# A change to a kernel

A Trainium2 kernel in raw Bass. Each change is traced through the code before it is run; then its result is given, and at the end why.

## The inputs

From the reference program:

~~~python
kernel_name = 'mk_xattn_ffn_d1_seqx_r4_f50d2b'
~~~

The reference program's inputs, by name, type and shape:

~~~text
x: float32 [8, 256, 512]
ctx_2048: float32 [8, 256, 512]
mask_Bx1x2048_fk1: float32 [8, 1, 512]
L0_xattn_Wq: float32 [256, 256]
L0_xattn_bq: float32 [256]
L0_xattn_Wk: float32 [256, 256]
L0_xattn_bk: float32 [256]
L0_xattn_Wv: float32 [256, 256]
L0_xattn_bv: float32 [256]
L0_ffn_gate_w: float32 [8, 512]
L0_ffn_w1: float32 [8, 704, 512]
L0_ffn_w2: float32 [8, 512, 352]
~~~

## The kernel

This version passes the check below. Parts that the changes do not touch are left out, as marked.

~~~python
from contextlib import ExitStack
import numpy as np
import concourse.bass as bass
from concourse import mybir
F32 = mybir.dt.float32
BF16 = mybir.dt.bfloat16
U32 = mybir.dt.uint32
I32 = mybir.dt.int32
ALU = mybir.AluOpType
ACT = mybir.ActivationFunctionType
X = mybir.AxisListType.X
B, C, T = 8, 256, 512
H, D = 16, 16
P = 128
UNITS = B * C // P
UH = P // D
NEG = 1.0e6
SCALE = 1.0 / float(np.sqrt(D))
EPS = 1e-5
E, I = 8, 352
TOKENS = B * C
CAP = TOKENS + P
ROW = T + 2
NT = 52
EARLY = 8
PAIRS = [(0, 0), (0, 1), (0, 2), (1, 0), (1, 1), (2, 0)]
RUNS = [(0, 3, 0), (3, 2, 1), (5, 1, 2)]
BIAS_ROW = D * len(PAIRS)
MAX_ROW = BIAS_ROW + 1
GROUP = 32
RAW_ROWS = BIAS_ROW + 1
ALL_ROWS = MAX_ROW + 3
W1N, W2N = 4 * 2 * I, 3 * T
WN = W1N + W2N
OFFSET, EXPERT, ROWS = range(3)
WRING = 3
ICHUNKS = [(0, 128), (128, 128), (256, 96)]
FIRST, LAST = -5, UNITS + 2
CHUNKS = 6
NPAIR = 16
# ... lines 41 to 47 stand in the diff
NSC = 3
def has(n):
    return 0 <= n < UNITS
def half(n):
    return n % 2
def batch(n):
    return n // 2
def parity(n):
    return (n // 2) % 2
def rows(n):
    return slice(n * P, n * P + P)
class Count:
    def __init__(self, sem, events, step=1):
        self.sem, self.step, self.no = sem, step, {}
        if callable(events):
            events = [(n, name) for n in range(FIRST, LAST + 1) for name in events(n)]
        for event in events:
            self.no[event] = len(self.no) + 1
    def at(self, n, name=None, back=0):
        no = self.no.get((n, name) if name is not None else n)
        return None if no is None or no <= back else (no - back) * self.step
    def total(self):
        return self.step * len(self.no)
FRONT = [[(0, m) for m in range(12, NPAIR)] + [(1, m) for m in range(NPAIR)],
         [(2, m) for m in range(NPAIR)] + [(3, m) for m in range(LEAD)]]
ALL = 2
def pairs_of(n, s):
    at = 3 * s if s < 4 else 2 * s + 4
    return FRONT[n][at:at + (3 if s < 4 else 2)]
def pair_of(n, i):
    m = LEAD + i
    return (n + 1, m) if m < NPAIR else (n + 2, m - NPAIR)
def maxima_of(n, s):
    front = {(0, 1): (0, 1), (0, 4): (1, 0), (1, 1): (1, 1), (1, 6): (2, ALL)}
    return [front[n, s]] if (n, s) in front else []
def heads_of(g):
    return slice(0, UH) if g == ALL else slice(4 * g, 4 * g + 4)
def front_events(n):
    ev = []
    for s in range(8):
# ... lines 88 to 97 left out
        ev += [(n, ("maxT", *part)) for part in maxima_of(n, s)]
# ... lines 99 to 101 left out
def tile_events(n):
    if 0 <= n < len(FRONT):
        return front_events(n)
    ahead = {"v": 1, "q": 3, "k": 3, "xT": -2, "logits": -2, "ranks": -2, "maxT": 1}
    ev = []
    for name in STEADY:
        if name == "xT" and n == TAIL:
            ev.append((n, "early"))
        if name == "maxT":
            if has(n + 1):
                ev.append((n, ("maxT", n + 1, ALL)))
# ... lines 113 to 115 left out
        elif has(pair_of(n, name)[0]):
            ev.append((n, ("max", *pair_of(n, name))))
# ... lines 118 to 120 left out
FIRST_TILES = ([(-3, "q"), (-3, "k"), (-2, "q"), (-2, "k")] + [(-1, ("max", 0, m)) for m in range(8)]
               + [(-1, "v"), (-1, ("maxT", 0, 0))] + [(-1, ("max", 0, m)) for m in range(8, 12)])
TILES = FIRST_TILES + [tile for n in range(LAST + 1) for tile in tile_events(n)]
MAXIMA = [(n, name[1:]) for n, name in TILES if name[0] == "maxT"]
TILE_NO = {tile: i for i, tile in enumerate(TILES)}
TAIL_NO = TILE_NO[TAIL, "early"]
# ... lines 127 to 170 left out
def attention(nc, load_expert, x, ctxt, mask, maskc, maskd, wq, wk, wv, bq, bk, bv, gate, ident, ut, iotas,
# ... lines 172 to 174 left out
    with st:
        def sb(name, shape, dt=F32):
            return st.enter_context(nc.sbuf_tensor(name, shape, dt))
        def sem(name):
            return st.enter_context(nc.semaphore(name))
# ... lines 180 to 226 left out
        before = sb("before", [P, E], BF16)
# ... lines 228 to 253 left out
        metay = sb("metay", [P, 2, 1])
        ids = sb("ids", [P, 2, 1], U32)
        xtp, atp, dp = tiles[0][:, 1, :], sc[2][:, :], pvb[:, :]
        gp = [tiles[1][:, 0, :], sc[0][:, :]]
        up = [tiles[1][:, 1, :], sc[1][:, :]]
        io_in = sem("io_in")
        mask_in = sem("mask_in")
        wq_in = sem("wq_in")
        wk_in = sem("wk_in")
        const_loaded = sem("const_loaded")
        const_made = sem("const_made")
        mask_made = sem("mask_made")
        mf_kept = sem("mf_kept")
        qf_in = sem("qf_in")
        mrow_kept = sem("mrow_kept")
        ones_made = sem("ones_made")
        padded = sem("padded")
        plan_made = sem("plan_made")
        pad_in = [sem(f"pad_in{e}") for e in range(E)]
        pads_in = sem("pads_in")
        passed = sem("passed")
        experts_in = sem("experts_in")
        xl_in = [sem(f"xl_in{k}") for k in range(2)]
        xt_ready, xt_made = sem("xt_ready"), sem("xt_made")
        copied = sem("copied")
        gate_done, up_done = sem("gate_done"), sem("up_done")
        silu_done, act_done = sem("silu_done"), sem("act_done")
        at_ready, at_made = sem("at_ready"), sem("at_made")
        down_done, y_made, y_added, noted = sem("down_done"), sem("y_made"), sem("y_added"), sem("noted")
        def of(ahead, *names):
            return lambda n: list(names) if has(n + ahead) else []
        ready = Count(sem("tile_ready"), TILES)
        drained = Count(sem("tile_drained"), [t for t in TILES if t[1] != "xT"])
        xt_out = Count(sem("xt_out"), of(-2, "xT"))
        scored = Count(sem("scored"), step_events)
        exped = Count(sem("exped"), step_events)
        pved = Count(sem("pved"), of(0, *range(8)))
        pv_out = Count(sem("pv_out"), of(0, 0, 1))
        pv_kept = [Count(sem(f"pv_kept{g}"), of(0, "g"), 16) for g in range(2)]
        x_in = [Count(sem(f"x_in{h}"), lambda n, h=h: ["x"] if has(n + 5) and half(n + 5) == h else [], 16)
# ... lines 294 to 300 stand in the diff
        stacked = [Count(sem(f"stacked{g}"), of(2 - g, "g"), 32) for g in range(2)]
        vmade = Count(sem("vmade"), of(1, "v"))
        maxsplit = Count(sem("maxsplit"), [(*part, i) for _, part in MAXIMA for i in range(3)])
        maxrows = Count(sem("maxrows"), [part for _, part in MAXIMA], 48)
        den_in = Count(sem("den_in"), of(-1, "d"), 16)
        rec_made = Count(sem("rec_made"), of(-1, "r", "m"))
        rec_kept = Count(sem("rec_kept"), of(-1, "k"), 16)
        post_in = Count(sem("post_in"), of(-1, "p"), 32)
        rb_in = Count(sem("rb_in"), of(-1, "rb"), 16)
        post = Count(sem("post"), of(-1, "mul", "x1"))
        x1_kept = Count(sem("x1_kept"), of(-2, "x"), 16)
        stats2 = Count(sem("stats2"), of(-2, "s", "a"))
        rstd2 = Count(sem("rstd2"), of(-2, "eps", "pow"))
        normed2 = Count(sem("normed2"), of(-2, "n"))
        twin = Count(sem("twin"), of(-2, "t"))
        choice = Count(sem("choice"), of(-2, "v8", "i8f", "sel", "selb"))
        gate_exp = Count(sem("gate_exp"), of(-2, "e"))
        place = Count(sem("place"), of(-2, "p0", "pos"))
        summed = Count(sem("summed"), of(-3, "s"))
        weight = Count(sem("weight"), of(-3, "t", "ex1", "w0", "w1"))
        routed = Count(sem("routed"), of(-3, 0, 1), 16)
        block = st.enter_context(nc.Block())
        early = ((io[:, :], iotas, io_in),
                 (wq_s[:, :, :], wq.rearrange("(c p) o -> p c o", p=P), wq_in),
                 (bqk[:, 0, :], bq, wq_in),
                 (wk_s[:, :, :], wk.rearrange("(c p) o -> p c o", p=P), wk_in),
                 (bqk[:, 1, :], bk, wk_in),
                 (mall, mask, mask_in))
        const = ((idf[:, :], ident),
                 (wv_s[:, :, :], wv.rearrange("(c p) o -> p c o", p=P)),
                 (bv_s[:, :], bv.rearrange("(o c) -> o c", o=1).broadcast_to([P, C])),
                 (mc[:, :, :], maskc),
                 (utf[:, :], ut),
                 (gate_s[:, :, :], gate.rearrange("(c p) e -> p c e", p=P)),
                 (md[:, :, :], maskd))
        CONST = 16 * len(const)
        MADE = 10
        def entry(eng, row, n, top):
            return eng.value_load(tab[0:1, row, bass.ds(n, 1)], min_val=0, max_val=top)
        def pairs(eng):
# ... lines 341 to 356 left out
        def _(sp):
# ... lines 358 to 429 left out
            def keep_maxima(w, g):
                heads = heads_of(g)
                n = 32 if g == ALL else 16
# ... lines 433 to 439 left out
            def unit(u):
# ... lines 441 to 463 left out
                if u == TAIL:
# ... lines 465 to 482 left out
                if u and has(u + 1):
                    keep_maxima(u + 1, ALL)
# ... lines 485 to 553 left out
        def _(pool):
# ... lines 555 to 558 left out
                pool.wait_ge(ones_made, 2 * h + 2)
            def values_out(u):
                w = u + 1
                pool.wait_ge(const_loaded, CONST)
                pool.wait_ge(drained.sem, drained.at(u, "v"))
                if (due := pved.at(u - 1, 7)) is not None:
                    pool.wait_ge(pved.sem, due)
                pool.tensor_tensor(vp[half(w)][:, :, :, 0:D],
                                   vt[:, :, :].rearrange("p c (h d) -> p c h d", d=D),
                                   mc[:, batch(w), :].rearrange("p (c a b) -> p c a b", a=1, b=1)
                                   .broadcast_to([P, 4, UH, D]), ALU.mult).then_inc(vmade.sem, 1)
            def scatter(u):
                v = u - 3
                pool.wait_ge(const_made, MADE)
                pool.wait_ge(ready.sem, ready.at(u - 1, "count" if u == LAST else "ranks"))
                pool.tensor_tensor(before[:, :], before[:, :], selb[:, :], ALU.add).then_inc(summed.sem, 1)
                pool.tensor_copy(xa[:, half(v), :, T + 1:T + 2],
                                 io[:, 88 + v:89 + v].rearrange("p (a o) -> p a o", a=1)
                                 .broadcast_to([P, 2, 1])).then_inc(weight.sem, 1)
                pool.wait_ge(gate_exp.sem, gate_exp.at(u - 1, "e"))
                pool.tensor_scalar(ex1[:, :], ex[:, :], 1.0, None, ALU.add).then_inc(weight.sem, 1)
                pool.wait_ge(weight.sem, weight.at(u, "ex1"))
                pool.tensor_tensor(xa[:, half(v), 0, T:T + 1], ex1[:, :], io[:, 2:3], ALU.pow
                                   ).then_inc(weight.sem, 1)
                pool.wait_ge(weight.sem, weight.at(u, "w0"))
                pool.tensor_tensor(xa[:, half(v), 1, T:T + 1], xa[:, half(v), 0, T:T + 1], ex[:, :],
                                   ALU.mult).then_inc(weight.sem, 1)
                pool.wait_ge(weight.sem, weight.at(u, "w1"))
                pool.wait_ge(place.sem, place.at(u - 1, "pos"))
                pool.wait_ge(normed2.sem, normed2.at(u - 1, "n"))
                pool.wait_ge(twin.sem, twin.at(u - 1, "t"))
                if (due := routed.at(u - 1, 1)) is not None:
                    pool.wait_ge(routed.sem, due)
                for j in range(2):
                    pool.indirect_dma_start(
                        routed_d, bass.IndirectOffsetOnAxis(ap=pos[:, half(v), j:j + 1], axis=0),
                        xa[:, half(v), j, :], None).then_inc(routed.sem, 16)
            def batch_rstd(u):
                at = ln[:, half(u + 5), :]
                pool.wait_ge(stats.sem, stats.at(u, "a"))
# ... lines 599 to 608 stand in the diff
                pool.wait_ge(rstd2.sem, rstd2.at(u, "eps"))
                pool.tensor_tensor(l2[:, 8:9], l2[:, 9:10], io[:, 1:2], ALU.pow).then_inc(rstd2.sem, 1)
            def part(u, side):
                w = u + 3 - side
                src = qkf[:, half(w), side, :]
                done = split[side]
                at = u - side
                pool.wait_ge(drained.sem, drained.at(at, "qk"[side]))
                if (due := split_kept[side].at(u - 1, "k")) is not None:
                    pool.wait_ge(split_kept[side].sem, due)
                pool.tensor_scalar(parts[:, side, 0, :], src, 1.0, None, ALU.mult).then_inc(done.sem, 1)
                pool.wait_ge(done.sem, done.at(u, 0))
                pool.tensor_tensor(rest[:, side, :], src, parts[:, side, 0, :], ALU.subtract
                                   ).then_inc(done.sem, 1)
                pool.wait_ge(done.sem, done.at(u, 1))
                pool.tensor_scalar(parts[:, side, 1, :], rest[:, side, :], 1.0, None, ALU.mult
                                   ).then_inc(done.sem, 1)
                pool.wait_ge(done.sem, done.at(u, 2))
                pool.tensor_tensor(parts[:, side, 2, :], rest[:, side, :], parts[:, side, 1, :],
                                   ALU.subtract).then_inc(done.sem, 1)
            def residual(u):
                v = u - 1
                pool.wait_ge(post_in.sem, post_in.at(u, "p"))
                pool.wait_ge(rb_in.sem, rb_in.at(u, "rb"))
                pool.tensor_tensor(att[:, :], num[:, :], rb[:, :], ALU.mult).then_inc(post.sem, 1)
                pool.wait_ge(post.sem, post.at(u, "mul"))
                if (due := x1_kept.at(u - 1, "x")) is not None:
                    pool.wait_ge(x1_kept.sem, due)
                if (due := normed2.at(u - 1, "n")) is not None:
                    pool.wait_ge(normed2.sem, due)
                pool.tensor_tensor(x1[:, half(v), :], att[:, :], xr[:, :], ALU.add).then_inc(post.sem, 1)
            ones_of(0)
            pool.wait_ge(io_in, 16)
            batch_rstd(-5)
            batch_rstd(-4)
            pool.wait_ge(normed.sem, normed.at(-4, "n"))
            ones_of(1)
            part(-3, 0)
            part(-2, 0)
            part(-1, 1)
# ... lines 649 to 682 left out
            pool.wait_ge(x1_kept.sem, x1_kept.at(TAIL - 1, "x"))
# ... lines 684 to 701 left out
        def _(act):
# ... lines 703 to 707 left out
            def transposed_out(u):
                act.wait_ge(ready.sem, ready.at(u, "xT"))
                if (due := drained.at(u - 1, "logits")) is not None:
                    act.wait_ge(drained.sem, due)
                nc.scalar.activation(xt[:, :, :], tiles[slot_no(u, "xT")][:, 0, :]
# ... lines 713 to 717 left out
            def normalize(u):
# ... lines 719 to 722 left out
                act.wait_ge(rstd.sem, rstd.at(u, "shift"))
# ... lines 724 to 762 left out
            product_out(TAIL, 1)
# ... lines 764 to 802 left out
        def _(dve):
# ... lines 804 to 816 left out
            def normalize(u):
# ... lines 818 to 821 left out
                dve.wait_ge(rstd.sem, rstd.at(u, "pow"))
                if (due := ready.at(w - 7 + half(w + 1), "q")) is not None:
                    dve.wait_ge(ready.sem, due)
                dve.tensor_scalar(xh[:, parity(w), half(w), :], xin[:, half(w), :], at[:, 6:7], at[:, 8:9],
                                  ALU.subtract, ALU.mult).then_inc(normed.sem, 1)
            def token_normalize(u):
                v = u - 2
                if not has(v):
                    return
                dve.wait_ge(rstd2.sem, rstd2.at(u, "pow"))
                if (due := routed.at(u - 1, 1)) is not None:
                    dve.wait_ge(routed.sem, due)
                dve.tensor_scalar(xa[:, half(v), 0, 0:T], x1[:, half(v), :], l2[:, 6:7], l2[:, 8:9],
                                  ALU.subtract, ALU.mult).then_inc(normed2.sem, 1)
            def token_stats(u, step):
                v = u - 2
                if not has(v):
                    return
                if step == 0:
                    dve.wait_ge(post.sem, post.at(u - 1, "x1"))
                    if (due := normed2.at(u - 1, "n")) is not None:
                        dve.wait_ge(normed2.sem, due)
                    dve.bn_stats(l2[:, 0:6], x1[:, half(v), :]).then_inc(stats2.sem, 1)
                if step == 1:
                    dve.wait_ge(stats2.sem, stats2.at(u, "s"))
                    dve.bn_aggr(l2[:, 6:8], l2[:, 0:6]).then_inc(stats2.sem, 1)
            def reciprocals(u, step):
                if not has(u - 1):
                    return
                if step == 0:
                    dve.wait_ge(den_in.sem, den_in.at(u, "d"))
                    dve.reciprocal(rec[:, 0, :], den[:, :]).then_inc(rec_made.sem, 1)
                if step == 1:
                    dve.wait_ge(rec_made.sem, rec_made.at(u, "r"))
                    if (due := rec_kept.at(u - 1, "k")) is not None:
                        dve.wait_ge(rec_kept.sem, due)
                    dve.tensor_tensor(rec[:, 1, :], rec[:, 0, :], md[:, batch(u - 1), :], ALU.mult
                                      ).then_inc(rec_made.sem, 1)
# ... lines 860 to 862 left out
            def maximum(u, w, j):
                if not has(w):
                    return
                t = tile_of(u, ("max", w, j))
                cols = mx[:, half(w), 2 * j:2 * j + 2]
                if w == 0 and j < 8:
                    at = 4 * (2 - 2 * (j % 2)) + j // 2
                    cols = mx[:, 0, at:at + 5:4]
                dve.tensor_reduce(cols, t[:, :, :], X, ALU.max, negate=True
                                  ).then_inc(drained.sem, 1)
            def split_maxima(u, w, g):
                if not has(w):
                    return
                n = 32 if g == ALL else 16
                t = tile_of(u, ("maxT", w, g))[0:n, 0, 0:P]
                no = MAXIMA.index((u, (w, g)))
                if no:
                    dve.wait_ge(maxrows.sem, maxrows.at(MAXIMA[no - 1][1]))
                dve.tensor_copy(mxt[0:n, 0, :], t).then_inc(maxsplit.sem, 1)
                dve.wait_ge(maxsplit.sem, maxsplit.at((w, g, 0)))
                dve.tensor_tensor(mxr[0:n, :], t, mxt[0:n, 0, :], ALU.subtract).then_inc(drained.sem, 1)
                dve.wait_ge(drained.sem, drained.at(u, ("maxT", w, g)))
                dve.tensor_copy(mxt[0:n, 1, :], mxr[0:n, :]).then_inc(maxsplit.sem, 1)
                dve.wait_ge(maxsplit.sem, maxsplit.at((w, g, 1)))
                dve.tensor_tensor(mxt[0:n, 2, :], mxr[0:n, :], mxt[0:n, 1, :], ALU.subtract
                                  ).then_inc(maxsplit.sem, 1)
            def choose(u, step):
                if not has(u - 2):
                    return
                if step == 1:
                    if (due := gate_exp.at(u - 1, "e")) is not None:
                        dve.wait_ge(gate_exp.sem, due)
                    dve.max(v8[:, :], tile_of(u, "logits")[:, 0, 0:E]).then_inc(choice.sem, 1)
                if step == 2:
                    dve.wait_ge(choice.sem, choice.at(u, "v8"))
                    dve.max_index(i8[:, :], v8[:, :], tile_of(u, "logits")[:, 0, 0:E]).then_inc(drained.sem, 1)
                if step == 3:
                    dve.wait_ge(drained.sem, drained.at(u, "logits"))
                    dve.tensor_copy(i8f[:, :], i8[:, :]).then_inc(choice.sem, 1)
                if step == 4:
                    dve.wait_ge(choice.sem, choice.at(u, "i8f"))
                    dve.tensor_tensor(sel[:, :, :], io[:, 8:16].rearrange("p (a e) -> p a e", a=1)
                                      .broadcast_to([P, 2, E]),
                                      i8f[:, 0:2].rearrange("p (j o) -> p j o", o=1).broadcast_to([P, 2, E]),
                                      ALU.is_equal).then_inc(choice.sem, 1)
                if step == 5:
                    dve.wait_ge(choice.sem, choice.at(u, "sel"))
                    if (due := summed.at(u, "s")) is not None:
                        dve.wait_ge(summed.sem, due)
                    dve.tensor_tensor(selb[:, :], sel[:, 0, :], sel[:, 1, :], ALU.add).then_inc(choice.sem, 1)
            def rows_of(u, step):
                v = u - 2
                if not has(v):
                    return
                if step == 0:
                    t = tile_of(u, "ranks")
                    for j in range(2):
                        dve.scalar_tensor_tensor(out=junk[:, j, :], in0=sel[:, j, :], scalar=1.0,
                                                 in1=t[:, 0, 0:E], op0=ALU.mult, op1=ALU.mult,
                                                 accum_out=posf[:, j:j + 1]
                                                 ).then_inc((place, drained)[j].sem, 1)
                if step == 1:
                    dve.wait_ge(place.sem, place.at(u, "p0"))
                    dve.wait_ge(drained.sem, drained.at(u, "ranks"))
                    if (due := routed.at(u - 1, 1)) is not None:
                        dve.wait_ge(routed.sem, due)
                    dve.tensor_copy(pos[:, half(v), :], posf[:, :]).then_inc(place.sem, 1)
            def projection_out(u, side):
                w = u + 3
                if not has(w):
                    return
                t = tile_of(u, "qk"[side])
                dve.wait_ge(ctx_in.sem, ctx_in.at(w - 3 - half(w), "c"))
                if (due := split[side].at(u - 2 + side, 1)) is not None:
                    dve.wait_ge(split[side].sem, due)
                dve.scalar_tensor_tensor(
                    out=qkf[:, half(w), side, :], in0=t[:, 0, :],
                    scalar=bqk[:, side, half(w):half(w) + 1], in1=mb[:, parity(w), :],
                    op0=ALU.add, op1=ALU.mult).then_inc(drained.sem, 1)
# ... lines 942 to 951 left out
            def first_unit():
                for m in (12, 13, 14):
                    maximum(0, 0, m)
                projection_out(-1, 1)
# ... lines 956 to 961 left out
                projection_out(-1, 0)
                split_maxima(0, 0, 1)
                for m in (2, 3, 4, 5, 6, 7):
                    maximum(0, 1, m)
                projection_out(0, 0)
                maximum(0, 1, 8)
                maximum(0, 1, 9)
                normalize(-1)
                split_maxima(0, 1, 0)
                maximum(0, 1, 10)
                maximum(0, 1, 11)
                batch_stats(0, 0)
                batch_stats(0, 1)
                for m in (12, 13, 14, 15):
                    maximum(0, 1, m)
                projection_out(0, 1)
            def second_unit():
                for m in (0, 1, 2):
                    maximum(1, 2, m)
                normalize(0)
                values_out(1)
                for m in (3, 4, 5):
                    maximum(1, 2, m)
                split_maxima(1, 1, 1)
                for m in (6, 7, 8, 9):
                    maximum(1, 2, m)
                reciprocals(1, 0)
                maximum(1, 2, 10)
                maximum(1, 2, 11)
                reciprocals(1, 1)
                projection_out(1, 0)
                maximum(1, 2, 12)
                maximum(1, 2, 13)
                maximum(1, 2, 14)
                batch_stats(1, 0)
                maximum(1, 2, 15)
                batch_stats(1, 1)
                maximum(1, 3, 0)
                maximum(1, 3, 1)
                split_maxima(1, 2, ALL)
                maximum(1, 3, 2)
                maximum(1, 3, 3)
                projection_out(1, 1)
            def unit(u):
                maximum(u, *pair_of(u, 0))
# ... lines 1007 to 1026 stand in the diff
                maximum(u, *pair_of(u, 10))
                choose(u, 0)
                choose(u, 1)
                choose(u, 2)
# ... lines 1031 to 1045 stand in the diff
            def do(ins):
                planned[0] += 1
                ins.then_inc(plan_made, 1)
                dve.wait_ge(plan_made, planned[0])
            FULL, NTF, SEG, SEG0, SEG1, T0 = range(6)
            num = io[0:1, 32:32 + NT]
            marks = [ge[:, i, :].rearrange("p (n e) -> p n e", e=E) for i in range(3)]
            CUM = sums[:, 2, E:2 * E]
            def plan_early():
                t = tile_of(TAIL, "early")
                dve.tensor_copy(f[:, T0, :], t[0:1, 0, 0:E]).then_inc(drained.sem, 1)
                dve.wait_ge(drained.sem, drained.at(TAIL, "early"))
                do(dve.tensor_copy(fi[:, 0, :], f[:, T0, :]))
                do(dve.tensor_scalar(fi[:, 1, :], fi[:, 0, :], 7, None, ALU.arith_shift_right))
                do(dve.tensor_copy(f[:, FULL, :], fi[:, 1, :]))
                do(dve.tensor_copy(fulls[:, 1:2], f[:, FULL, 0:1]))
                do(dve.tensor_tensor(fulls[:, 2:3], fulls[:, 1:2], f[:, FULL, 1:2], ALU.add))
                do(dve.tensor_tensor(fulls[:, 3:4], fulls[:, 2:3], f[:, FULL, 2:3], ALU.add))
                do(dve.tensor_scalar(fulls[:, 1:4], fulls[:, 1:4], float(EARLY), None, ALU.min))
                do(dve.tensor_tensor(taken[:, 0:3], fulls[:, 1:4], fulls[:, 0:3], ALU.subtract))
                do(dve.tensor_scalar(f[:, SEG1, 0:2], f[:, FULL, 0:2], -float(P), float(CAP), ALU.mult, ALU.add))
                ne = [1, EARLY, 3]
                g0, g1 = (m[:, 0:EARLY, 0:3] for m in marks[0:2])
                do(dve.tensor_copy(marks[2], num.rearrange("p (n o) -> p n o", o=1).broadcast_to([1, NT, E])))
                do(dve.tensor_tensor(g0, marks[2][:, 0:EARLY, 0:3], fulls[:, 1:4].rearrange("p (o e) -> p o e", o=1)
                                     .broadcast_to(ne), ALU.is_ge))
                do(dve.tensor_tensor(g1, g0, f[0:1, SEG1:SEG1 + 1, 0:3].broadcast_to(ne), ALU.mult))
                do(dve.tensor_reduce(tf[:, 0, 0:EARLY], g0, X, ALU.add))
                do(dve.tensor_reduce(tf[:, 1, 0:EARLY], g1, X, ALU.add))
                do(dve.tensor_scalar(tab[:, OFFSET, 0:EARLY], tf[:, 0, 0:EARLY], float(WRING - 1), float(WN),
                                     ALU.min, ALU.mult))
                do(dve.tensor_scalar(tf[:, 3, :], num, float(P), None, ALU.mult))
                do(dve.tensor_tensor(tf[:, 2, 0:EARLY], tf[:, 3, 0:EARLY], tf[:, 1, 0:EARLY], ALU.add))
                do(dve.tensor_scalar(tab[:, ROWS, 0:EARLY], tf[:, 2, 0:EARLY], float(E * CAP), None, ALU.min))
                do(dve.tensor_scalar(f[:, SEG0, :], taken[:, 1:E + 1], float(P), float(CAP), ALU.mult, ALU.add))
                do(dve.tensor_scalar(marks[2], marks[2], float(EARLY), None, ALU.subtract))
                do(dve.tensor_scalar(tf[:, 4, :], num, taken[:, 0:1], float(EARLY), ALU.add, ALU.subtract))
                do(dve.tensor_scalar(tf[:, 3, :], tf[:, 4, :], float(P), None, ALU.mult))
                assert planned[0] == EARLY_PLANNED
            def plan_rows():
                t = tile_of(LAST - 1, "count")
# ... lines 1087 to 1098 left out
                do(dve.scalar_tensor_tensor(out=f[:, SEG, :], in0=f[:, NTF, :], scalar=-float(P), in1=f[:, SEG0, :],
                                            op0=ALU.mult, op1=ALU.add))
                ne = [1, NT, E]
                do(dve.tensor_tensor(marks[0], marks[2], sums[:, 2:3, E:2 * E].broadcast_to(ne), ALU.is_ge))
                do(dve.tensor_tensor(marks[1], marks[0], f[0:1, SEG:SEG + 1, :].broadcast_to(ne), ALU.mult))
# ... lines 1104 to 1109 left out
            def plan_experts():
                do(dve.tensor_copy(ends[:, :], CUM))
                do(dve.tensor_scalar(tf[:, 4, :], tf[:, 2, :], float(WRING), float(-WRING), ALU.is_ge, ALU.mult))
                do(dve.tensor_scalar(tf[:, 5, :], tf[:, 2, :], float(2 * WRING), float(-WRING), ALU.is_ge, ALU.mult))
                do(dve.tensor_tensor(tf[:, 6, :], tf[:, 4, :], tf[:, 5, :], ALU.add))
                do(dve.tensor_tensor(tf[:, 7, :], tf[:, 6, :], tf[:, 2, :], ALU.add))
                do(dve.tensor_scalar(tab[:, OFFSET, EARLY:], tf[:, 7, EARLY:], float(WN), None, ALU.mult))
# ... lines 1117 to 1119 left out
                do(dve.tensor_scalar(pairi[:, 2:3], pairi[:, 1:2], 2.0, 1.0, ALU.mult, ALU.subtract))
# ... lines 1121 to 1142 left out
            def scale(n, k):
                dve.wait_ge(down_done, n + 2)
                dve.wait_ge(noted, (n + 1) * 2)
                dve.tensor_scalar(y[:, k, :], dp, metay[:, k, 0:1], None, ALU.mult).then_inc(y_made, 1)
            def multiply(n, k):
# ... lines 1148 to 1151 left out
                dve.tensor_tensor(ac[:, k, :], sg[:, k, :], up[k][:, 0:I], ALU.mult).then_inc(act_done, 1)
# ... lines 1153 to 1190 left out
            dve.tensor_scalar(mf[:, 1, :], mall[0:1, :], 1.0, NEG / SCALE, ALU.subtract, ALU.mult
                              ).then_inc(mask_made, 1)
            dve.wait_ge(wq_in, 32)
            projection_out(-3, 0)
            dve.wait_ge(wk_in, 32)
            projection_out(-3, 1)
            dve.tensor_copy(mrow[:, 0, :], mall[:, :]).then_inc(mask_made, 1)
            dve.tensor_scalar(mrow[:, 1, :], mall[:, :], 1.0, NEG / SCALE, ALU.subtract, ALU.mult
                              ).then_inc(mask_made, 1)
            key_parts(-2)
            projection_out(-2, 0)
            projection_out(-2, 1)
# ... lines 1203 to 1210 left out
            split_maxima(-1, 0, 0)
# ... lines 1212 to 1222 left out
            token_stats(UNITS, 0)
            token_stats(UNITS, 1)
            fetch(1, 1)
            token_normalize(UNITS)
# ... lines 1227 to 1230 left out
            reciprocals(UNITS, 0)
            reciprocals(UNITS, 1)
# ... lines 1233 to 1237 left out
            for step in range(6):
                choose(UNITS, step)
# ... lines 1240 to 1242 left out
            rows_of(UNITS, 0)
            rows_of(UNITS, 1)
# ... lines 1245 to 1247 left out
            token_stats(UNITS + 1, 0)
            token_stats(UNITS + 1, 1)
            scale(2, 0)
            note(3, 1)
            token_normalize(UNITS + 1)
# ... lines 1253 to 1257 left out
            for step in range(6):
                choose(UNITS + 1, step)
            rows_of(UNITS + 1, 0)
            rows_of(UNITS + 1, 1)
# ... lines 1262 to 1280 left out
        def _(pe):
            def slot(u, name):
# ... lines 1283 to 1286 left out
                for last in (TILES[b] for b in back if b >= 0):
                    if last[1] == "xT":
# ... lines 1289 to 1292 left out
            def scores(u, s, j):
                g, c = s // 4, s % 4
                h = 4 * g + j
                if u == 0 and c == 0 and j == 0:
                    pe.wait_ge(stacked[g].sem, stacked[g].at(g - 2, "g"))
                if s == 0 and j == 0:
                    pe.wait_ge(maxrows.sem, maxrows.at((u, 0 if u < 2 else ALL)))
                if u < 2 and s == 4 and j == 0:
                    pe.wait_ge(maxrows.sem, maxrows.at((u, 1)))
                if (due := exped.at(u, (s, j), back=NSC)) is not None:
                    pe.wait_ge(exped.sem, due)
                nc.tensor.matmul(sc[(32 * u + 4 * s + j) % NSC][:, :],
                                 ks[half(u)][0:ALL_ROWS, h, c * P:c * P + P],
                                 qs[half(u)][0:ALL_ROWS, h, :], start=True, stop=True
                                 ).then_inc(scored.sem, 1)
# ... lines 1308 to 1337 left out
            def project(u, side):
                w = u + 3
                if not has(w):
                    return
                t = slot(u, "qk"[side])
                if side == 0:
                    pe.wait_ge(normed.sem, normed.at(w - 4 - half(w), "n"))
                else:
                    pe.wait_ge(ctx_in.sem, ctx_in.at(w - 3 - half(w), "c"))
                weight, source = ((wq_s, xh), (wk_s, cin))[side]
                for c in range(2):
                    last = nc.tensor.matmul(t[:, 0, :], weight[:, c, half(w) * P:half(w) * P + P],
                                            source[:, parity(w), c, :], start=(c == 0), stop=(c == 1))
                last.then_inc(ready.sem, 1)
# ... lines 1352 to 1363 left out
            def transpose_tokens(u):
                if not has(u - 2):
                    return
                pe.wait_ge(normed2.sem, normed2.at(u, "n"))
                t = slot(u, "xT")
                for c in range(4):
                    last = nc.tensor.transpose(t[:, 0, c * P:c * P + P],
                                               xa[:, half(u), 0, c * P:c * P + P], idf[:, :])
                last.then_inc(ready.sem, 1)
            def logits(u):
                if not has(u - 2):
                    return
                pe.wait_ge(xt_out.sem, xt_out.at(u, "xT"))
                t = slot(u, "logits")
# ... lines 1378 to 1381 left out
            def ranks(u):
                if not has(u - 2):
                    return
                pe.wait_ge(choice.sem, choice.at(u, "selb"))
                t = slot(u, "ranks")
                if (due := summed.at(u, "s")) is not None:
                    pe.wait_ge(summed.sem, due)
                nc.tensor.matmul(t[:, 0, 0:E], ones[0:1, :], first[:, :], start=True, stop=False)
                nc.tensor.matmul(t[:, 0, 0:E], upper[:, :], selb[:, :], start=False, stop=False)
                nc.tensor.matmul(t[:, 0, 0:E], ones[:, :], before[:, :], start=False, stop=True
                                 ).then_inc(ready.sem, 1)
            def count_early():
                pe.wait_ge(summed.sem, summed.at(TAIL, "s"))
                t = slot(TAIL, "early")
                nc.tensor.matmul(t[:, 0, 0:E], ones[:, :], before[:, :], start=True, stop=True).then_inc(ready.sem, 1)
# ... lines 1397 to 1400 left out
            def transpose_maxima(u, w, g):
                last = 7 if g == 0 else NPAIR - 1
                pe.wait_ge(drained.sem, max(drained.at(n, ("max", w, last)) or 0 for n in (u - 1, u)))
                t = slot(u, ("maxT", w, g))
                n, at = (32, 0) if g == ALL else (16, 16 * g)
                nc.tensor.transpose(t[0:n, 0, 0:P], mx[:, half(w), at:at + n], idf[:, :]).then_inc(ready.sem, 1)
            def transpose_rows(n, k):
                pe.wait_ge(xl_in[k], ((n - k) // 2 + 1) * 16)
                if later(n, 1):
                    pe.wait_ge(xt_made, n)
                for c in range(4):
                    last = nc.tensor.transpose(xtp[:, c * P:c * P + P], xl[:, k, c * P:c * P + P], idf[:, :])
                last.then_inc(xt_ready, 1)
# ... lines 1414 to 1434 left out
                last.then_inc(down_done, 1)
            def raw(u, i):
                w, m = pair_of(u, i)
                if has(w):
                    raw_scores(u, w, m)
            def front(u):
                for s in range(8):
                    todo = pairs_of(u, s)
                    scores(u, s, 0)
                    scores(u, s, 1)
                    scores(u, s, 2)
                    for w, m in todo[:1]:
                        raw_scores(u, w, m)
                    scores(u, s, 3)
                    if s == 0 and u:
                        product(u - 1, 7)
                    if s:
                        product(u, s - 1)
                    for w, m in todo[1:]:
                        raw_scores(u, w, m)
                    if s == VALUES_AT[u]:
                        values(u)
                    if u == 0 and s == 0:
                        project(-1, 1)
                    if u == 0 and s == 1:
                        project(-1, 0)
                    if s == 3:
                        project(u, 0)
                    for w, g in maxima_of(u, s):
                        transpose_maxima(u, w, g)
                    if s == 7:
                        project(u, 1)
            def unit(u):
                scores(u, 0, 0)
                scores(u, 0, 1)
                scores(u, 0, 2)
                raw(u, 0)
                scores(u, 0, 3)
                if u > len(FRONT):
                    product(u - 1, 6)
# ... lines 1475 to 1538 stand in the diff
            pe.wait_ge(wk_in, 32)
            project(-3, 1)
            project(-2, 0)
            project(-2, 1)
            pe.wait_ge(qf_in, 5 * 16)
            for m in range(8):
                first_raw(-1, m)
            pe.wait_ge(const_loaded, CONST)
            values(-1)
            pe.wait_ge(const_made, MADE)
            pe.wait_ge(ones_made, 4)
            transpose_maxima(-1, 0, 0)
            for m in range(8, 12):
                raw_scores(-1, 0, m)
            pe.sem_inc(down_done, 1)
            for u in range(len(FRONT)):
                front(u)
            for u in range(len(FRONT), UNITS):
                unit(u)
            def gate(n, k):
                off = entry(pe, OFFSET, n, (WRING - 1) * WN)
                if later(n, EARLY):
                    expert = entry(pe, EXPERT, n, E - 1)
                    pe.wait_ge(experts_in, expert + 1)
                pe.wait_ge(xt_made, n + 1)
                if later(n, 2):
                    pe.wait_ge(act_done, n - 1)
                expand(k, off, gp[k], 0, gate_done)
                return off
            def tile(n, k):
                off = gate(n, k)
                transpose_act(n - 1, 1 - k)
                transpose_rows(n + 1, 1 - k)
                expand(k, off, up[k], I, up_done)
                down(n - 1, 1 - k)
            for e in range(WRING):
                pe.wait_ge(weights_in[e], 16 * CHUNKS)
            off = gate(0, 0)
            product(TAIL, 6)
            product(TAIL, 7)
            transpose_rows(1, 1)
# ... lines 1580 to 1590 left out
            logits(UNITS)
# ... lines 1592 to 1594 left out
            ranks(UNITS)
# ... lines 1596 to 1605 left out
            logits(UNITS + 1)
            off = gate(5, 1)
            ranks(UNITS + 1)
# ... lines 1609 to 1659 left out
~~~

## The check

Each version is built for the chip and then run in the instruction-level simulator with its race detector on. The run must end, and the outputs must be finite and agree with the reference within bounds. A version can fail by a data race, a semaphore race, a deadlock, NaN or inf, wrong values, a read of memory that it has not written, or a refusal by the build. The simulator fills memory that was never written with NaN and refuses most reads of bytes that still belong to an earlier tile.

## Change 1, to the kernel above

~~~diff
--- before.py
+++ after.py
@@ -41,7 +41,7 @@
 LEAD = 4
 VALUES_AT = 1, 0
 NPR = 3
-STEADY = (0, 1, 2, "v", 3, 4, 5, 6, "q", "xT", 7, 8, 9, 10, "logits", 11, 12, "maxT", 13, "k", "ranks", 14, 15)
+STEADY = (0, 1, 2, "v", 3, 4, 5, 6, "q", "xT", 7, 8, 9, 10, "logits", 11, 12, "maxT", "k", 13, "ranks", 14, 15)
 NSLOT = 2
 TAIL = UNITS - 1
 EARLY_PLANNED, PADS_PLANNED, ROWS_PLANNED, ALL_PLANNED = 22, 24, 39, 49
@@ -294,7 +294,7 @@
                 for h in range(2)]
         ctx_in = Count(sem("ctx_in"), lambda n: ["c"] if half(n) and has(n + 3) else [], 32)
         stats = Count(sem("stats"), of(5, "s", "a"))
-        rstd = Count(sem("rstd"), of(5, "eps", "pow", "shift"))
+        rstd = Count(sem("rstd"), lambda n: ["eps", "pow"] + ["shift"] * (n > 0) if has(n + 5) else [])
         normed = Count(sem("normed"), of(5, "n"))
         split = [Count(sem(f"split{side}"), of(3 - side, 0, 1, 2, 3)) for side in range(2)]
         split_kept = [Count(sem(f"split_kept{side}"), of(3 - side, "k"), 3 * 16) for side in range(2)]
@@ -599,10 +599,11 @@
                 pool.tensor_scalar(at[:, 9:10], at[:, 7:8], EPS, None, ALU.add).then_inc(rstd.sem, 1)
                 pool.wait_ge(rstd.sem, rstd.at(u, "eps"))
                 pool.tensor_tensor(at[:, 8:9], at[:, 9:10], io[:, 1:2], ALU.pow).then_inc(rstd.sem, 1)
-                pool.wait_ge(rstd.sem, rstd.at(u, "pow"))
-                pool.tensor_scalar(at[:, 10:11], at[:, 6:7], at[:, 8:9], -1.0, ALU.mult, ALU.mult
-                                   ).then_inc(rstd.sem, 1)
-                pool.wait_ge(rstd.sem, rstd.at(u, "shift"))
+                if u > 0:
+                    pool.wait_ge(rstd.sem, rstd.at(u, "pow"))
+                    pool.tensor_scalar(at[:, 10:11], at[:, 6:7], at[:, 8:9], -1.0, ALU.mult, ALU.mult
+                                       ).then_inc(rstd.sem, 1)
+                    pool.wait_ge(rstd.sem, rstd.at(u, "shift"))
             def token_rstd(u):
                 pool.wait_ge(stats2.sem, stats2.at(u, "a"))
                 pool.tensor_scalar(l2[:, 9:10], l2[:, 7:8], EPS, None, ALU.add).then_inc(rstd2.sem, 1)
@@ -1007,20 +1008,20 @@
                 maximum(u, *pair_of(u, 1))
                 maximum(u, *pair_of(u, 2))
                 values_out(u)
+                maximum(u, *pair_of(u, 3))
                 token_stats(u, 0)
-                maximum(u, *pair_of(u, 3))
+                token_stats(u, 1)
+                if u == TAIL:
+                    plan_early()
                 maximum(u, *pair_of(u, 4))
-                token_stats(u, 1)
                 maximum(u, *pair_of(u, 5))
                 reciprocals(u, 0)
                 maximum(u, *pair_of(u, 6))
+                reciprocals(u, 1)
                 token_normalize(u)
-                if u == TAIL:
-                    plan_early()
                 projection_out(u, 0)
                 batch_stats(u, 0)
                 batch_stats(u, 1)
-                reciprocals(u, 1)
                 maximum(u, *pair_of(u, 7))
                 maximum(u, *pair_of(u, 8))
                 maximum(u, *pair_of(u, 9))
@@ -1031,15 +1032,15 @@
                 choose(u, 3)
                 maximum(u, *pair_of(u, 11))
                 maximum(u, *pair_of(u, 12))
-                split_maxima(u, u + 1, ALL)
                 choose(u, 4)
                 choose(u, 5)
+                split_maxima(u, u + 1, ALL)
+                projection_out(u, 1)
+                maximum(u, *pair_of(u, 13))
+                rows_of(u, 0)
+                rows_of(u, 1)
                 if u == TAIL:
                     fetch(0, 0)
-                maximum(u, *pair_of(u, 13))
-                projection_out(u, 1)
-                rows_of(u, 0)
-                rows_of(u, 1)
                 maximum(u, *pair_of(u, 14))
                 maximum(u, *pair_of(u, 15))
             planned = [0]
@@ -1475,64 +1476,64 @@
                 product(u - 1, 7)
                 raw(u, 1)
                 scores(u, 1, 0)
+                raw(u, 2)
                 scores(u, 1, 1)
                 scores(u, 1, 2)
-                raw(u, 2)
                 scores(u, 1, 3)
                 values(u)
+                raw(u, 3)
                 scores(u, 2, 0)
                 scores(u, 2, 1)
-                raw(u, 3)
                 scores(u, 2, 2)
                 raw(u, 4)
-                scores(u, 2, 3)
                 product(u, 0)
                 product(u, 1)
+                if u == TAIL:
+                    count_early()
+                scores(u, 2, 3)
                 raw(u, 5)
                 scores(u, 3, 0)
+                scores(u, 3, 1)
                 raw(u, 6)
-                scores(u, 3, 1)
                 scores(u, 3, 2)
                 scores(u, 3, 3)
                 project(u, 0)
                 scores(u, 4, 0)
                 scores(u, 4, 1)
-                if u == TAIL:
-                    count_early()
                 transpose_tokens(u)
                 scores(u, 4, 2)
+                raw(u, 7)
                 scores(u, 4, 3)
-                raw(u, 7)
                 raw(u, 8)
                 product(u, 2)
                 product(u, 3)
                 raw(u, 9)
                 scores(u, 5, 0)
                 scores(u, 5, 1)
+                scores(u, 5, 2)
                 raw(u, 10)
-                scores(u, 5, 2)
                 scores(u, 5, 3)
                 logits(u)
-                if u == TAIL:
-                    transpose_rows(0, 0)
                 scores(u, 6, 0)
                 scores(u, 6, 1)
                 raw(u, 11)
+                scores(u, 6, 2)
                 raw(u, 12)
+                scores(u, 6, 3)
                 product(u, 4)
                 product(u, 5)
                 if has(u + 1):
                     transpose_maxima(u, u + 1, ALL)
-                scores(u, 6, 2)
-                scores(u, 6, 3)
+                project(u, 1)
+                if u == TAIL:
+                    transpose_rows(0, 0)
                 scores(u, 7, 0)
                 raw(u, 13)
-                project(u, 1)
                 scores(u, 7, 1)
                 ranks(u)
                 scores(u, 7, 2)
+                scores(u, 7, 3)
                 raw(u, 14)
-                scores(u, 7, 3)
                 raw(u, 15)
             pe.wait_ge(wq_in, 32)
             project(-3, 0)
~~~

### Trace

1. The hunks in order.
 - `STEADY`: "k" moves ahead of 13. It sets the numbers in `TILES`, hence `ready`, `drained` and the two slots of `tiles`.
 - `rstd`: "shift" stays only for n > 0, so the semaphore's counts change.
 - `batch_rstd` (Pool): the write of `at[:, 10:11]` and two waits become conditional on u > 0.
 - DVE `unit`, first hunk: `token_stats`, `plan_early`, `reciprocals(u, 1)` and `token_normalize` change places. Buffers: `l2`, `rec`, `f`, `tf`, `tab`, `xa`.
 - DVE `unit`, second hunk: `split_maxima` goes after `choose(u, 5)`, `projection_out(u, 1)` before maximum 13, `fetch(0, 0)` after `rows_of`.
 - PE `unit`: raws, scores, products, `count_early`, `project(u, 1)` and `transpose_rows(0, 0)` change places. PSUM: `tiles`, `sc`, `pvb`.

2. Does PE issue tiles in the new order? For a middle u = 5 the PE text gives raw 0, 1, 2, v, 3, 4, 5, 6, q, xT, 7, 8, 9, 10, logits, 11, 12, maxT, k, 13, ranks, 14, 15. `STEADY` now reads exactly so. Units 0 and 1 go through `front_events` and are untouched. Match.

3. Does DVE drain in that order? It goes 0, 1, 2, `values_out`, 3 to 6, `projection_out(u, 0)`, 7 to 10, `choose` step 2 (logits), 11, 12, `split_maxima`, `projection_out(u, 1)`, 13, `rows_of` (ranks), 14, 15. xT is excluded from `drained` and goes to `xt_out`. The n-th increment is the n-th event.

4. At u = TAIL = 15, `count_early` now stands before raw 5, raw 6 and q, although `tile_events` puts "early" after q. Is that a mismatch? `pair_of(15, i)` gives unit 16 or 17, and w = 18 for q and k, so all are absent; v and maxT need unit 16 and are absent too. The tiles left are early, xT, logits, ranks. PE issues these in that order, and DVE drains early, logits, ranks. No mismatch.

5. Can PE hang at the earlier `count_early`? It waits `summed.at(TAIL, "s")`, posted by Pool's `scatter(15)` after `ready.at(14, "ranks")`, a tile of the previous unit. The increment precedes the `gate_exp` wait. Could Pool sit in `residual(15)` first, needing `rec` from DVE, while DVE sits in `plan_early`? In the passing kernel `reciprocals(u, 1)` also followed `plan_early`, so a residual ahead of scatter would already have closed that cycle. If `token_rstd(15)` comes first on Pool, both `token_stats` steps now precede `plan_early`, so it can run. `token_stats(15, 0)` needs `post.at(14, "x1")`, which concerns unit 13 and needs no later score of unit 15. Pool's exact order is left out; the printed edges show no cycle.

6. Scores and products. `sc` uses (32u + 4s + j) % 3 and the scores keep their sequence, so each slot index and `back=NSC` agree. `product(u, 0)` and `product(u, 1)` now precede `scores(u, 2, 3)`; they need exponentials of steps 0 and 1, whose scores are already issued. With `NPR = 3`, the exponential of step 6 reuses the buffer of step 3, and `product(u, 3)` is issued before `scores(u, 6, 0)`. So `scores(u, 6, 3)` ahead of `product(u, 4)` can obtain exped (6, 0). The ring's own waits are left out, but the issue order makes no cycle.

7. `split_maxima` after `choose(u, 5)`: `choose` step 5 waits `summed.at(u, "s")`, which wants ranks of u - 1. PE's raw 13 may wait for maxT to drain, but ranks of u - 1 is already out. For u = 2 `summed.at` is None and guarded. `choose` 4 needs logits, issued earlier. Nothing waits in a circle.

8. `projection_out(u, 1)` earlier: it overwrites `qkf[:, half(w), 1]`, w = u + 3, after `split[side].at(u - 2 + side, 1)`, which is part(u - 1, 1) with w = u + 1, the same half. The guarding wait travels with the call.

9. `reciprocals(u, 1)` before `token_normalize`: it keeps its waits on `rec_made` and `rec_kept.at(u - 1, "k")`. `token_normalize` keeps `rstd2` and `routed`; `l2` is not rewritten until `token_stats(u + 1, 0)`, which waits `normed2.at(u, "n")`. Covered.

10. `transpose_rows(0, 0)` writes `xtp`, bank 1 of `tiles[0]`, while ranks and logits use index 0, a different bank. Its loads depend on the plan and the routed rows. `scatter(15)` needs pos, normed2 and twin of 14, not ranks of 15, so ranks behind it on PE is not a cycle. `gate(0, 0)` writes `tiles[1][:, 0, :]` after `xt_made`; by its name `fetch(0, 0)` supplies that, now after `rows_of` has drained ranks. Its body is left out.

11. `rstd` counts: -5 gives eps 1, pow 2; -4 gives 3, 4; unit 0 ends at 12; unit 1 has 13, 14, 15. Pool writes match. DVE `normalize` waits "pow" and reads columns 6 and 8 only. ACT `normalize` waits "shift", which for u <= 0 would be None. `normalize(-1)` and `normalize(0)` are printed on DVE, and DVE's `unit` has none, so ACT takes u >= 1. The calls for -5 to -2 are left out.

12. With the trailing wait gone, can DVE's wait for 2 (pow of -5) be met by eps of -4 instead? Both increments are Pool instructions on one queue. The Trainium skill calls GpSimd strict FIFO per Q7 core and has an instruction complete only when all eight cores are done. Each core finishes its share of pow before starting eps, so eps cannot complete first. The two use different halves of `ln`, so no data passes between them; eps to pow keeps its wait.

13. Weighing: tile orders agree on both engines and at TAIL, and every moved read keeps its wait. The riskiest access is DVE's read of `at[:, 8:9]` behind `rstd.at(u, "pow")`, closed by Pool's in-order completion. Next is the hidden owner of the first four normalizes. The forecast is a pass.

Verdict before the run: it passes the check (chance of passing: 77 in 100).

### Result

The version passed the check. It also gave the right result on a Trainium2 chip.

## Why change 1 passed

A near version deadlocked:

~~~text
DeadlockException: Deadlock detected!
simulate(): machine quiescent with 48 timeline(s) still parked — deadlock:
  core 0 I-1425: parked on SemWait { wait: SyncWait { sync_type: semaphore, id: 178, ant_name: Some("stats2"), wait_mode: sem_ge_imm, wait_value: Some(8), wait_reg: None }, receive_overhead_ns: 35 }
  core 0 I-2609: parked on SemWait { wait: SyncWait { sync_type: semaphore, id: 150, ant_name: Some("scored"), wait_mode: sem_ge_imm, wait_value: Some(158), wait_reg: None }, receive_overhead_ns: 8 }
[cut]
~~~

From that version to this one (the hunks that bear on the fault; 5 others are left out):

~~~diff
--- before.py
+++ after.py
@@ -1518,20 +1518,21 @@
                 scores(u, 6, 1)
                 raw(u, 11)
-                project(u, 1)
                 scores(u, 6, 2)
+                raw(u, 12)
+                scores(u, 6, 3)
+                product(u, 4)
+                product(u, 5)
                 if has(u + 1):
                     transpose_maxima(u, u + 1, ALL)
-                product(u, 4)
-                product(u, 5)
-                ranks(u)
-                raw(u, 12)
-                scores(u, 6, 3)
-                raw(u, 13)
+                project(u, 1)
                 if u == TAIL:
                     transpose_rows(0, 0)
                 scores(u, 7, 0)
+                raw(u, 13)
+                scores(u, 7, 1)
+                ranks(u)
+                scores(u, 7, 2)
+                scores(u, 7, 3)
                 raw(u, 14)
-                scores(u, 7, 1)
-                scores(u, 7, 2)
                 raw(u, 15)
             pe.wait_ge(wq_in, 32)
~~~

The easiest break is a lost `scores` call while reordering PE's `unit`. `scored` and `exped` number events, and `scores` waits `exped.at(u, (s, j), back=NSC)`. After the change `unit` still issues 32 scores in order; the line that matters is `scores(u, 7, 3)` after `scores(u, 7, 2)`.

In the near version the span from `scores(u, 7, 0)` to `raw(u, 15)` has (7, 1) and (7, 2), but no (7, 3): 31 per unit.

The counts tie to the message, taking 32 events per unit (`step_events` is left out). Units 0 and 1 use `front` and give 64. Units 2, 3 and 4 give 31 each, so `scored` ends at 157. `scores(5, 0, 0)` is event 161 and waits for `exped` 158. That exponential, of (4, (7, 1)), waits for `scored` 158, which the blocked score would supply. Three lost scores equal `NSC = 3`: unit 4's first score needed only `exped` 126, with 126 scored.

The parked `scored` wait of 158 fits exactly. The `stats2` wait of 8 is `stats2.at(5, "a")`, likely Pool's `token_rstd(5)`: PE never reaches `raw(5, 0)`, so DVE stays ahead of `token_stats(5, 0)`.

The deciding rule, one increment per numbered event, comes from the code (`Count`). The chip run gave the right result for the passing version; the near version on a chip is not run.

The trace in hindsight. Step 6 bears most on the near version's fault: "the scores keep their sequence, so each slot index and `back=NSC` agree". A recount gives 32 scores, four for each of eight steps. The trace did not single this out; step 13 ranked the `rstd` read highest.

Steps 5, 6, 10 and 11 leaned on left-out lines: Pool's order, the `NPR` ring's waits, the body of `fetch`, and who runs the first four normalizes. The pass settles these for the simulator, and the chip's right result agrees.

To carry over. When an unrolled issue list is reordered under numbered semaphore events, count that every event is still issued exactly once per unit: a missing one can stall only units later, once the losses equal the ring depth.
